# A change to a kernel

A Trainium2 kernel in Tile for eight cores. Each change is traced through the code before it is run; then its result is given, and at the end why.

## The inputs

From the reference program:

~~~python
kernel_name = 'mk_xattn_ffn_d1_seqx_r4_360664'
~~~

The reference program's inputs, by name, type and shape, before any split over the cores:

~~~text
x: bfloat16 [4, 512, 512]
ctx_1024: bfloat16 [4, 512, 256]
L0_xattn_Wq: bfloat16 [512, 512]
L0_xattn_bq: bfloat16 [512]
L0_xattn_Wk: bfloat16 [256, 512]
L0_xattn_bk: bfloat16 [512]
L0_xattn_Wv: bfloat16 [256, 512]
L0_xattn_bv: bfloat16 [512]
L0_xattn_Wkv_dca: bfloat16 [256, 1024]
L0_xattn_bkv_dca: bfloat16 [1024]
L0_xattn_qn_w: bfloat16 [32]
L0_xattn_qn_b: bfloat16 [32]
L0_xattn_kn_w: bfloat16 [32]
L0_xattn_kn_b: bfloat16 [32]
L0_xattn_kn_dca_w: bfloat16 [32]
L0_xattn_kn_dca_b: bfloat16 [32]
L0_xattn_Wo: bfloat16 [512, 512]
L0_xattn_bo: bfloat16 [512]
L0_ffn_Wr: bfloat16 [512, 7]
L0_ffn_br: bfloat16 [7]
L0_ffn_gate_bias: bfloat16 [7]
L0_ffn_Wup: bfloat16 [7, 512, 512]
L0_ffn_bup: bfloat16 [7, 512]
L0_ffn_Wgate: bfloat16 [7, 512, 512]
L0_ffn_bgate: bfloat16 [7, 512]
L0_ffn_Wdown: bfloat16 [7, 512, 512]
L0_ffn_bdown: bfloat16 [7, 512]
L0_ffn_Wsu: bfloat16 [512, 512]
L0_ffn_bsu: bfloat16 [512]
L0_ffn_Wsg: bfloat16 [512, 512]
L0_ffn_bsg: bfloat16 [512]
L0_ffn_Wsd: bfloat16 [512, 512]
L0_ffn_bsd: bfloat16 [512]
~~~

## The kernel

This version passes the check below. Parts that the changes do not touch are left out, as marked.

~~~python
import contextlib
import numpy as np
import ml_dtypes
import concourse.bass as bass
from concourse.libnrt import PhysicalAddress, TRN2_NUM_CORES_PER_NODE, get_dma_mask_from_physical, logical_to_physical_core_id
import concourse.tile as tile
from concourse import mybir
BF = mybir.dt.bfloat16
F32 = mybir.dt.float32
# ... lines 10 to 16 stand in the diff
        "ctx_1024": (("core_a", "core_b"), None, None),
    }
def _consts():
    p = np.arange(128)
    t = np.zeros((128, C_END), np.float32)
    t[:, C_ID:C_ID + 128] = np.eye(128)
    same = (p[:, None] // 32) == (p[None, :] // 32)
    t[:, C_CEN:C_CEN + 128] = np.eye(128) - same / 32.0
# ... lines 25 to 46 stand in the diff
                                         "bdown", "Wsu", "bsu", "Wsg", "bsg", "Wsd", "bsd")}
    with (
        tc.sbuf_pool(name="wts", bufs=1) as wp,
        tc.sbuf_pool(name="acts", bufs=1) as ap,
        tc.sbuf_pool(name="work", bufs=3) as kp,
        tc.psum_pool(name="ps", bufs=1) as pp,
    ):
        pre = tc.sbuf_pool(name="pre", bufs=1)
        pq = pre.__enter__()
        def big(dt=F32):
            return pp.tile([128, 2, 512], dt, name="big", tag="big", bufs=2)
        def one(shape=(128, 512), dt=F32):
            return pp.tile(list(shape), dt, name="one", tag="one", bufs=4)
        ubuf = [ap.tile([128, 4, 128], BF, name=f"ub{i}") for i in range(2)]
        sbuf = [ap.tile([128, 4, 128], BF, name=f"sb{i}") for i in range(2)]
        wz = ap.tile([128, 512], BF, name="wz")
        nc.vector.memset(wz[:], 0.0)
        wps = one()
        for _ in range(10):
            nc.tensor.matmul(wps[:], wz[:, 0:128], wz[:], start=True, stop=True)
        x_sb = ap.tile([128, 2, 512], BF, name="x_sb")
        y_sb = pq.tile([128, 4, 256], BF, name="y_sb")
        cst = wp.tile([128, C_EARLY], BF, name="cst")
        cst2 = wp.tile([128, C_END - C_EARLY], BF, name="cst2")
        wkv = wp.tile([128, 2, 1024], BF, name="wkv")
# ... lines 72 to 78 stand in the diff
        bd = wp.tile([8, 512], BF, name="bd")
        bo_row = wp.tile([1, 512], BF, name="bo_row")
        wr = wp.tile([128, 4, 16], BF, name="wr")
        rbr = wp.tile([2, 16], BF, name="rbr")
        kt = lambda a: a.rearrange("(k p) d -> p k d", p=128)
        bk_v = W["bk"].rearrange("(g hh two d) -> two g hh d", g=2, hh=4, two=2)
        bv_v = W["bv"].rearrange("(g hh two d) -> two g hh d", g=2, hh=4, two=2)
        nc.vector.memset(wr[:], 0.0)
        nc.vector.memset(rbr[:], 0.0)
        nc.vector.memset(rbr[0:1, 15:16], -3.0e38)
        big_loads = []
        def load(eng, out_ap, in_ap, behind=3):
            d = eng.dma_start(out=out_ap, in_=in_ap)
            if len(big_loads) >= behind:
                dep(tc, d, big_loads[-behind], True)
            big_loads.append(d)
        load(nc.sync, x_sb[:], x_rows(ins["x"]), 9)
        load(nc.scalar, cst[:], cst_d[:, 0:C_EARLY], 9)
        load(nc.sync, y_sb[:], kt(ins["ctx_1024"][0]), 9)
        for i in range(2):
            nc.gpsimd.dma_start(out=rows[4 + 2 * i:6 + 2 * i, :].rearrange("g (hh d) -> g hh d", hh=4),
                                in_=(bk_v, bv_v)[i][0])
# ... lines 101 to 115 stand in the diff
            nc.gpsimd.dma_start(out=rows2[2 * i:2 * i + 2, :].rearrange("g (hh d) -> g hh d", hh=4), in_=v[1])
        nc.gpsimd.dma_start(out=rows2[4:8, :], in_=W["bkv_dca"][512:1024].rearrange("(g p) -> g p", p=128))
        nc.gpsimd.dma_start(out=bo_row[:], in_=W["bo"].unsqueeze(0))
        nc.gpsimd.dma_start(out=wr[:, :, 0:7], in_=F["Wr"].rearrange("(k p) e -> p k e", p=128))
        for o, b in ((0, "br"), (8, "br")):
            nc.gpsimd.dma_start(out=rbr[0:1, o:o + 7], in_=F[b].unsqueeze(0))
        nc.gpsimd.dma_start(out=rbr[1:2, 8:15], in_=F["gate_bias"].unsqueeze(0))
        nc.gpsimd.dma_start(out=frows[0:28, :], in_=F["bup"].rearrange("e (g p) -> (e g) p", p=128))
        nc.gpsimd.dma_start(out=frows[28:32, :], in_=F["bsu"].rearrange("(g p) -> g p", p=128))
# ... lines 125 to 127 left out
        nc.gpsimd.dma_start(out=bd[7:8, :], in_=F["bsd"].unsqueeze(0))
        wall = [wp.tile([128, 8, 4, 512], BF, name=f"wall{j}") for j in range(3)]
        wu, wg, wdn = [[w[:, (e + 7) % 8] for e in range(8)] for w in wall]
        names = [("Wsu", "Wsg", "Wsd", 7)] + [("Wup", "Wgate", "Wdown", e) for e in range(7)]
        for cols in ((0, 1), (2,)):
            for nms in names:
                e = nms[3]
                for j in cols:
                    load(nc.sync, wall[j][:, e], kt(F[nms[j]] if e == 7 else F[nms[j]][e]))
        ident = cst[:, C_ID:C_ID + 128]
        cen = cst[:, C_CEN:C_CEN + 128]
# ... lines 139 to 159 stand in the diff
            nc.vector.bn_aggr(out=out2[:, 0:2], in_=st[:])
            nc.scalar.activation(out=out2[:, 2:3], in_=out2[:, 1:2], func=AF.Ln, bias=eps_ap)
            return nc.scalar.activation(out=out2[:, 3:4], in_=out2[:, 2:3], func=AF.Exp, scale=-0.5)
        yt = pq.tile([128, 2, 512], BF, name="yt")
        xnt = pq.tile([128, 4, 256], BF, name="xnt")
        s4s = []
        for t in range(2):
            s4 = kp.tile([128, 4], F32, name="s4")
            ln_stats(x_sb[:, t, :], eps[:, 0:1], s4)
            s4s.append(s4)
        for k in range(2):
            ps = one((128, 512), BF)
            for t in range(4):
                nc.tensor.transpose(ps[:, t * 128:(t + 1) * 128], y_sb[:, t, k * 128:(k + 1) * 128], ident)
            (nc.vector.tensor_copy if k else nc.scalar.copy)(out=yt[:, k, :], in_=ps[:])
        for t in range(2):
            s4 = s4s[t]
            xn = kp.tile([128, 512], BF, name="xn")
            ap_ins = nc.vector.tensor_scalar(out=xn[:], in0=x_sb[:, t, :], scalar1=s4[:, 0:1], scalar2=s4[:, 3:4],
                                             op0=OP.subtract, op1=OP.mult)
            ps = one((128, 4, 128), BF)
            for k in range(4):
                nc.tensor.transpose(ps[:, k, :], xn[:, k * 128:(k + 1) * 128], ident)
            nc.vector.tensor_copy(out=xnt[:, :, t * 128:(t + 1) * 128], in_=ps[:])
        rt = wp.tile([128, 12], F32, name="rt")
        ps = one((128, 12), BF)
        nc.tensor.transpose(ps[:], rows[:], ident[0:12, 0:12])
        nc.vector.tensor_copy(out=rt[:], in_=ps[:])
        bk_m = [rt[:, 4 + g:5 + g] for g in range(4)]
        wkv_h = wkv[:].rearrange("p k (h two d) -> p k h two d", two=2, d=32)
# ... lines 190 to 309 stand in the diff
        mask = ap.tile([128, 2, 8], BF, name="mask")
# ... lines 311 to 317 stand in the diff
            s = big()
            pt = kp.tile([128, 2, 512], BF, name="pt")
# ... lines 320 to 363 stand in the diff
            pa = pas[t]
            s4 = kp.tile([128, 4], F32, name="s4")
            ln_stats(pa[:], eps[:, 0:1], s4)
            for half in range(2):
                hs = slice(half * 256, (half + 1) * 256)
# ... lines 369 to 374 stand in the diff
            nc.vector.tensor_copy(out=xt2[:, :, t * 128:(t + 1) * 128], in_=ps[:])
        lok = ap.tile([128, 1], BF, name="lok")
# ... lines 377 to 389 stand in the diff
            pcs = pgc[:, 16:40].rearrange("p (a e) -> p a e", a=3)
            nc.tensor.matmul(pg, ones[0:2, :], rbr[:], start=True, stop=False)
            for k in range(4):
                nc.tensor.matmul(pg, xt2[:, k, t * 128:(t + 1) * 128], wr[:, k, :], start=False, stop=(k == 3))
            gt = kp.tile([128, 16], F32, name="gt")
            m8 = kp.tile([128, 8], F32, name="m8")
            mk = kp.tile([128, 8], F32, name="mk")
            zz = kp.tile([128, 8], F32, name="zz")
            sm = kp.tile([128, 3], F32, name="sm")
            nc.vector.tensor_copy(out=gt[:], in_=pg)
            nc.vector.max(out=m8[:], in_=gt[:, 8:16])
            nc.vector.tensor_scalar(out=mask[:, t, :], in0=gt[:, 8:16], scalar1=m8[:, 1:2], scalar2=None, op0=OP.is_ge)
            if t == 0:
                nc.tensor.matmul(pcs[:, 0, :], tri, mask[:, 0, :], start=True, stop=True)
            else:
                nc.tensor.matmul(pcs[:, 1, :], ones, mask[:, 0, :], start=True, stop=False)
                nc.tensor.matmul(pcs[:, 1, :], tri, mask[:, 1, :], start=False, stop=True)
                nc.tensor.matmul(pcs[:, 2, 7:8], ones, lok[:], start=True, stop=True)
                nc.tensor.matmul(pcs[:, 2, 0:7], ones, mask[:, 0, 0:7], start=True, stop=False)
                nc.tensor.matmul(pcs[:, 2, 0:7], ones, mask[:, 1, 0:7], start=False, stop=True)
            nc.vector.tensor_tensor(out=posm[:, t, :], in0=pcs[:, t, :], in1=mask[:, t, :], op=OP.mult)
            if t == 1:
                nc.vector.tensor_scalar(out=cnt[:, 0:7], in0=pcs[:, 2, 0:7], scalar1=1.0, scalar2=128.0, op0=OP.max,
                                        op1=OP.min)
                okc = kp.tile([128, 1], F32, name="okc")
                nc.vector.reduce_max(out=okc[:], in_=pcs[:, 2, 0:7], axis=AX.X)
                last_cnt[0] = nc.vector.scalar_tensor_tensor(out=cnt[:, 7:8], in0=okc[:], scalar=128.0, in1=pcs[:, 2, 7:8],
                                               op0=OP.is_le, op1=OP.mult)
            nc.vector.tensor_scalar(out=mk[:], in0=gt[:, 8:16], scalar1=m8[:, 1:2], scalar2=1.0, op0=OP.is_ge,
                                    op1=OP.subtract)
            nc.vector.scalar_tensor_tensor(out=zz[:], in0=mk[:], scalar=1e30, in1=gt[:, 0:8], op0=OP.mult, op1=OP.add)
            nc.vector.reduce_max(out=sm[:, 2:3], in_=zz[:], axis=AX.X, negate=True)
            ex = nc.scalar.activation(out=zz[:], in_=zz[:], func=AF.Exp, bias=sm[:, 2:3], accum_out=sm[:, 0:1])
            nc.vector.reciprocal(out=sm[:, 1:2], in_=sm[:, 0:1])
            nc.vector.tensor_scalar(out=prob[:, t, 0:7], in0=zz[:, 0:7], scalar1=sm[:, 1:2], scalar2=None, op0=OP.mult)
            nc.gpsimd.tensor_copy(out=pb[:, t, 0:7], in_=prob[:, t, 0:7])
            return ex
        def router_t(t):
            ps = one((8, 128), BF)
            nc.tensor.transpose(ps[:], pb[:, t, :], ident)
# ... lines 430 to 433 left out
        def up0(t):
            pu = one((128, 4, 128))
# ... lines 436 to 439 left out
            with tc.issue_after(last_cnt[0].ins) if t else contextlib.nullcontext():
                nc.vector.tensor_tensor(out=us[:, t], in0=pu[:],
                                        in1=frt[:, 28:32].unsqueeze(2).to_broadcast([128, 4, 128]), op=OP.add)
        def gate0(t, past=False):
            sl = kp.tile([128, 4, 128], BF, name="sl0")
            ph = one((128, 4, 128))
            for i in range(4):
                for k in range(4):
                    nc.tensor.matmul(ph[:, i, :], wg[0][:, k, i * 128:(i + 1) * 128], us[:, t, k, :],
                                     start=(k == 0), stop=(k == 3))
            with tc.issue_after(last_exp.ins) if not past else contextlib.nullcontext():
                for i in range(4):
                    nc.scalar.activation(out=sl[:, i, :], in_=ph[:, i, :], func=AF.Silu, bias=frt[:, 60 + i:61 + i])
            return nc.gpsimd.tensor_mul(out=gs[:, :, t * 128:(t + 1) * 128], in0=sl[:], in1=us[:, t])
        frt = wp.tile([128, 64], F32, name="frt")
        def biases():
# ... lines 456 to 502 stand in the diff
                            mybir.EngineType.Pool, mybir.EngineType.SP], min_val=0,
            max_val=128, skip_runtime_bounds_check_because="clamped to 1..128, or to 0..128, when it is written")
        *ns, fast = ns
        regs_of = {}
        for eng, name in ((nc.tensor, "pe"), (nc.vector, "dve"), (nc.scalar, "act")):
            regs = [eng.shape_register(i) for i in range(7)]
            shapes = [[(1, n)] for n in ns]
            if name == "act":
                regs += [eng.shape_register(7 + i) for i in range(7)]
                shapes += [[(1, n), (128, 4)] for n in ns]
            for i in range(0, len(regs), 4):
                eng.move_shape(regs[i:i + 4], shapes[i:i + 4])
            regs_of[name] = regs
        def sized(name, e, f, aps, kw):
            r = regs_of[name][e - 1]
            return f(**{k: a.shape_from_register(r) for k, a in aps.items()}, **kw)
        def exact_attention(xp):
            parts = ((0, 496), (496, 512))
            tm = xp.tile([128, 2, 512], BF, name="xtm")
# ... lines 522 to 529 stand in the diff
                    in1=cst[:, bass.ds(hh + C_B, 1)].unsqueeze(2).to_broadcast([128, 1, 128]), op=OP.mult)
                s = one()
                nc.tensor.matmul(s[:], qm[:], kT[:, bass.ds(g, 1), :], start=True, stop=True)
                mx = xp.tile([128, 2], F32, name="xmx")
                nl = xp.tile([128, 2], F32, name="xnl")
                p = xp.tile([128, 512], BF, name="xp")
                sc = 32 * float(32 ** -0.5)
                for j, (lo, hi) in enumerate(parts):
                    nc.vector.reduce_max(out=mx[:, j:j + 1], in_=s[:, lo:hi], axis=AX.X)
                nc.vector.tensor_scalar(out=mx[:], in0=mx[:], scalar1=-sc, scalar2=None, op0=OP.mult)
                for j, (lo, hi) in enumerate(parts):
                    nc.scalar.activation(out=p[:, lo:hi], in_=s[:, lo:hi], func=AF.Exp, scale=sc,
                                         bias=mx[:, j:j + 1], accum_out=nl[:, j:j + 1])
                nc.vector.reciprocal(out=nl[:], in_=nl[:])
                for j, (lo, hi) in enumerate(parts):
                    nc.vector.tensor_scalar(out=p[:, lo:hi], in0=p[:, lo:hi], scalar1=nl[:, j:j + 1], scalar2=None,
                                            op0=OP.mult)
                ps = one((128, 4, 128), BF)
                for kt in range(4):
                    nc.tensor.transpose(ps[:, kt, :], p[:, kt * 128:(kt + 1) * 128], ident)
                pT = xp.tile([128, 4, 128], BF, name="xpT")
                nc.vector.tensor_copy(out=pT[:], in_=ps[:])
                po = one((128, 32))
                for j, v in enumerate(vh):
                    nc.tensor.matmul(po[:], pT[:, min(j, 3), :], v, start=(j == 0), stop=(j == 4))
                nc.vector.tensor_copy(out=tm[:].rearrange("p t d -> p (t d)")[:, bass.ds(i * 32, 32)], in_=po[:])
            for t in range(2):
                pc = one((128, 4, 128))
                for g in range(4):
                    nc.tensor.matmul(pc[:, g, :], tm[:, t, g * 128:(g + 1) * 128], ident, start=True, stop=True)
                nc.vector.tensor_tensor(out=ctxt[:, t], in0=pc[:],
                                        in1=bvt[:].unsqueeze(2).to_broadcast([128, 4, 128]), op=OP.add)
                residual(t)
                for g in range(4):
                    project(t, g)
        def exact_ffn(xp):
            for t in range(2):
                acc = one()
                nc.tensor.matmul(acc[:], probT[:, t * 128:(t + 1) * 128], bd[:], start=True, stop=True)
                nc.vector.tensor_tensor(out=x1[:, t, :], in0=acc[:], in1=x1[:, t, :], op=OP.add)
            with tc.For_i(0, 8) as e:
# ... lines 571 to 573 left out
                for w, src, dst, col in ((wall[0], xt2, u, 0), (wall[1], u, h, 32)):
                    ph = big()
                    pv = ph[:].rearrange("p a (b n) -> p (a b) n", b=2)
                    for i in range(4):
                        for k in range(4):
                            nc.tensor.matmul(pv[:, i, :], w[:, bass.ds(e, 1), k, i * 128:(i + 1) * 128], src[:, k, :],
                                             start=(k == 0), stop=(k == 3))
                    nc.vector.tensor_tensor(out=dst[:], in0=pv, in1=frt[:, bass.ds(col + 4 * e, 4)].unsqueeze(
                        2).to_broadcast([128, 4, 256]), op=OP.add)
                nc.scalar.activation(out=s[:], in_=h[:], func=AF.Silu)
                nc.vector.tensor_mul(out=s[:], in0=s[:], in1=u[:])
                for t in range(2):
                    acc = one()
                    for k in range(4):
                        nc.tensor.matmul(acc[:], s[:, k, t * 128:(t + 1) * 128], wall[2][:, bass.ds(e, 1), k, :],
                                         start=(k == 0), stop=(k == 3))
                    nc.vector.scalar_tensor_tensor(out=x1[:, t, :], in0=acc[:], scalar=prob[:, t, bass.ds(e, 1)],
                                                   in1=x1[:, t, :], op0=OP.mult, op1=OP.add)
            for a in (posm, prob, pb, probT, us, gs):
                nc.vector.memset(a[:], 0.0)
        up0(1)
        pre.__exit__(None, None, None)
        with tc.If(fast < 128, name="exact"):
            with tc.sbuf_pool(name="exact", bufs=1) as xp:
# ... lines 598 to 603 stand in the diff
                exact_ffn(xp)
        junk = wp.tile([1, 1], F32, name="junk")
        to_silu = nc.scalar.activation(out=junk[:], in_=posm[0:1, 0, 0:1], func=AF.Silu)
        ffn = tc.sbuf_pool(name="ffn", bufs=2, reuse_waits="tile")
        fp = ffn.__enter__()
        selTs, gTs, sels = {}, {}, {}
        xbuf = [fp.tile([128, 4, 128], BF, name=f"xb{i}", bufs=1) for i in range(2)]
        pss = fp.tile([128, 8], F32, name="pss", bufs=1)
        def gather(e):
            sel = fp.tile([128, 2, 128], BF, name=f"sel{e}", bufs=1)
            for t in range(2):
                nc.vector.tensor_scalar(out=sel[:, t, :], in0=iota, scalar1=posm[:, t, e - 1:e], scalar2=None,
                                        op0=OP.is_equal)
            px = one((128, 4, 128))
# ... lines 618 to 626 left out
        def back(e):
            sel = sels[e]
            px = big()
            for t in range(2):
                nc.tensor.matmul(px[:, 0, t * 128:(t + 1) * 128], sel[:, t, :], ident, start=True, stop=True)
            for t in range(2):
                nc.tensor.matmul(px[:, 0, 256:257], sel[:, t, :], pb[:, t, e - 1:e], start=(t == 0), stop=(t == 1))
            selT = fp.tile([128, 2, 128], BF, name=f"selT{e}", bufs=1)
            nc.scalar.copy(out=selT[:].rearrange("p t n -> p (t n)"), in_=px[:, 0, 0:256])
            nc.vector.tensor_copy(out=pss[:, e:e + 1], in_=px[:, 0, 256:257])
            selTs[e] = selT
        def up(e):
            col = 4 * (e - 1)
            pu = one((128, 4, 128))
# ... lines 641 to 644 left out
            for i in range(4):
                sized("dve", e, nc.vector.tensor_scalar, dict(out=ubuf[e % 2][:, i, :], in0=pu[:, i, :]),
                      dict(scalar1=frt[:, col + i:col + i + 1], scalar2=None, op0=OP.add))
        def gate(e):
            col = 32 + 4 * (e - 1)
            ph = one((128, 4, 128))
# ... lines 651 to 654 left out
            if True:
                for i in range(4):
                    sized("act", e, nc.scalar.activation, dict(out=sbuf[e % 2][:, i, :], in_=ph[:, i, :]),
                          dict(func=AF.Silu, bias=frt[:, col + i:col + i + 1]))
            gT = fp.tile([128, 4, 128], BF, name=f"gT{e}", bufs=1)
# ... lines 660 to 675 left out
        mine = [ap.tile(s, BF, name=f"mine{i}") for i, s in enumerate(shapes)]
        every = [fp.tile([128, 7, s[1] * 256], BF, name=f"every{i}", bufs=1) for i, s in enumerate(shapes)]
# ... lines 678 to 680 left out
        def base(acc, t, c, first):
            cs = slice(c * 256, (c + 1) * 256)
            ts = slice(t * 128, (t + 1) * 128)
            nc.tensor.matmul(acc, probT[:, ts], bd[:, cs], start=first, stop=False, skip_group_check=True)
            for k in range(4):
                nc.tensor.matmul(acc, gs[:, k, ts], wdn[0][:, k, cs], start=False, stop=False, skip_group_check=True)
        def down(e0, c):
            es = [e for e in (e0, e0 + 1) if e < 8]
            pe = big()
            for i, e in enumerate(es):
# ... lines 691 to 693 left out
            eo = fp.tile([128, 512], BF, name="eo", bufs=4)
            for i, e in enumerate(es):
                dst, src = eo[:, i * 256:(i + 1) * 256], pe[:, 0, i * 256:(i + 1) * 256]
                if i == 0:
                    nc.scalar.mul(out=dst, in_=src, mul=pss[:, e:e + 1])
                else:
                    nc.vector.tensor_scalar(out=dst, in0=src, scalar1=pss[:, e:e + 1], scalar2=None, op0=OP.mult)
            return [(e, eo[:, i * 256:(i + 1) * 256]) for i, e in enumerate(es)]
        def scatter(acc, t, eos):
            for e, eo in eos:
                nc.tensor.matmul(acc, selTs[e][:, t, :], eo, start=False, stop=(e == 7), skip_group_check=True)
        acc = one((128, 2, 256))
# ... lines 706 to 714 left out
        accs = [one((128, 256)) for _ in range(2)]
# ... lines 716 to 718 left out
        nc.vector.tensor_tensor(out=mine[0][:], in0=acc[:], in1=x1[:, :, 0:256], op=OP.add)
# ... lines 720 to 723 left out
        for t in range(2):
            scatter(accs[t][:], t, eos)
            nc.vector.tensor_tensor(out=mine[1 + t][:, 0, :], in0=accs[t][:], in1=x1[:, t, 256:512], op=OP.add)
# ... lines 727 to 739 left out
        for i, (ts, cs) in enumerate(((slice(0, 2), slice(0, 256)), (slice(0, 1), slice(256, 512)),
                                      (slice(1, 2), slice(256, 512)))):
# ... lines 742 to 755 left out
def _ap(h):
    return h[tuple(slice(None) for _ in h.shape)]
~~~

## The check

Each version is built for the chip and then run in the instruction-level simulator with its race detector on. The run must end, and the outputs must be finite and agree with the reference within bounds. A version can fail by a data race, a semaphore race, a deadlock, NaN or inf, wrong values, a read of memory that it has not written, or a refusal by the build. The simulator fills memory that was never written with NaN and refuses most reads of bytes that still belong to an earlier tile. Tile gives a tile its slot at its first write; tiles of one tag take their slots in the order in which the code first writes them, while other ready work may be reordered; a deadlock over slots is found when the kernel is built. The race detector takes semaphore waits and drains, with what follows from them, as order. Queue order serves between TensorE's matmuls and transposes, except in the row-tile case below; on another engine it does not order a compute instruction's write after an earlier compute instruction's read, whatever the distance. It also counts as data races, when nothing orders them, two engines on one PSUM bank and 32-partition quadrant, reads included; two matmuls from different row tiles of one tiling mode into one bank and quadrant; and two Pool instructions in which different Q7 cores both read or both write the same 16 partitions, the cores being counted from each operand's start partition. A wait on an engine's compute instruction covers its earlier compute instructions. Most reads of SBUF or PSUM bytes last written under another tensor's name are refused, padding included.

## Change 1, to the kernel above

~~~diff
--- before.py
+++ after.py
@@ -10,7 +10,7 @@
 AF = mybir.ActivationFunctionType
 OP = mybir.AluOpType
 AX = mybir.AxisListType
-C_ID, C_CEN, C_B, C_MASK, C_EARLY, C_TRI, C_ONE, C_IOTA, C_END = 0, 128, 256, 272, 274, 274, 402, 530, 658
+C_ID, C_CEN, C_B, C_EARLY, C_MASK, C_TRI, C_ONE, C_IOTA, C_END = 0, 128, 256, 260, 260, 324, 452, 580, 708
 def input_shard_spec():
     return {
         "x": (("core_a", "core_b"), "hbm", None),
@@ -25,22 +25,15 @@
     t[:, C_TRI:C_TRI + 128] = p[:, None] <= p[None, :]
     t[:, C_ONE:C_ONE + 128] = 1.0
     t[:, C_IOTA:C_IOTA + 128] = p[None, :] + 1
-    for g in range(2):
-        for h in range(8):
-            t[:, C_B + g * 8 + h] = ((p // 32 + 4 * g) == h) / 32.0
-    t[:, C_MASK] = p < 112
-    t[:, C_MASK + 1] = p >= 112
-    e = np.zeros((8, 256), np.float32)
-    for g in range(2):
-        for m in range(128):
-            e[4 * g + m // 32, g * 128 + m] = 1.0
-    return t.astype(ml_dtypes.bfloat16), e.astype(ml_dtypes.bfloat16)
+    for h in range(4):
+        t[:, C_B + h] = (p // 32 == h) / 32.0
+    t[:, C_MASK:C_MASK + 32] = (p < 112)[:, None]
+    t[:, C_MASK + 32:C_MASK + 64] = (p >= 112)[:, None]
+    return t.astype(ml_dtypes.bfloat16)
 def kernel(tc, ins, outs):
     nc = tc.nc
     out = outs[0]
-    cst_np, exp_np = _consts()
-    cst_d = nc.inline_tensor(cst_np, name="cst_tab")
-    exp_d = nc.inline_tensor(exp_np, name="exp_tab")
+    cst_d = nc.inline_tensor(_consts(), name="cst_tab")
     W = {k: _ap(ins["L0_xattn_" + k]) for k in ("Wq", "bq", "Wk", "bk", "Wv", "bv", "Wkv_dca", "bkv_dca",
                                           "qn_w", "qn_b", "kn_w", "kn_dca_w", "Wo", "bo")}
     F = {k: _ap(ins["L0_ffn_" + k]) for k in ("Wr", "br", "gate_bias", "Wup", "bup", "Wgate", "bgate", "Wdown",
@@ -72,7 +65,6 @@
         wd = wp.tile([128, 2, 1024], BF, name="wd")
         wq = wp.tile([128, 4, 512], BF, name="wq")
         wo = wp.tile([128, 4, 512], BF, name="wo")
-        etab = pq.tile([8, 256], BF, name="etab")
         rows = wp.tile([12, 128], BF, name="rows")
         rows2 = wp.tile([12, 128], BF, name="rows2")
         frows = wp.tile([64, 128], BF, name="frows")
@@ -101,15 +93,15 @@
         nc.gpsimd.dma_start(out=rows[8:12, :], in_=W["bkv_dca"][0:512].rearrange("(g p) -> g p", p=128))
         nc.gpsimd.dma_start(out=rows[0:4, :], in_=W["bq"].rearrange("(g p) -> g p", p=128))
         load(nc.scalar, wkv[:, :, 0:512], kt(W["Wk"]), 9)
-        load(nc.sync, wq[:], kt(W["Wq"]), 9)
+        load(nc.sync, wq[:, :, 0:256], kt(W["Wq"][:, 0:256]), 9)
         load(nc.scalar, wd[:, :, 0:512], kt(W["Wkv_dca"][:, 0:512]), 9)
         nc.scalar.preload_act_table_set("natural_log_exp_and_others")
-        load(nc.sync, wkv[:, :, 512:1024], kt(W["Wv"]), 4)
-        nc.gpsimd.dma_start(out=etab[:], in_=exp_d[:, :])
         for i, b in ((8, "qn_b"), (9, "kn_w"), (10, "kn_dca_w"), (11, "qn_w")):
             nc.gpsimd.dma_start(out=rows2[i:i + 1, :].rearrange("a (r d) -> a r d", r=4),
                                 in_=W[b].unsqueeze(0).unsqueeze(0).to_broadcast([1, 4, 32]))
-        load(nc.sync, wd[:, :, 512:1024], kt(W["Wkv_dca"][:, 512:1024]), 4)
+        load(nc.sync, wkv[:, :, 512:1024], kt(W["Wv"]), 9)
+        load(nc.sync, wd[:, :, 512:1024], kt(W["Wkv_dca"][:, 512:1024]), 5)
+        load(nc.sync, wq[:, :, 256:512], kt(W["Wq"][:, 256:512]), 4)
         load(nc.sync, cst2[:], cst_d[:, C_EARLY:C_END], 4)
         load(nc.sync, wo[:], kt(W["Wo"]), 4)
         for i, v in enumerate((bk_v, bv_v)):
@@ -139,21 +131,16 @@
         tri = cst2[:, C_TRI - C_EARLY:C_TRI - C_EARLY + 128]
         ones = cst2[:, C_ONE - C_EARLY:C_ONE - C_EARLY + 128]
         iota = cst2[:, C_IOTA - C_EARLY:C_IOTA - C_EARLY + 128]
-        cmask = cst[:, C_MASK:C_MASK + 2]
+        cmask = cst2[:, C_MASK - C_EARLY:C_MASK - C_EARLY + 64].rearrange("p (m c) -> p m c", m=2)
         eps = wp.tile([128, 2], F32, name="eps")
         nc.vector.memset(eps[:, 0:1], 1e-5)
         nc.vector.memset(eps[:, 1:2], 1e-6)
-        ym3 = pq.tile([128, 2, 128], BF, name="ym3")
-        yd3 = pq.tile([128, 2, 128], BF, name="yd3")
-        nc.vector.memset(ym3[:], 0.0)
-        nc.vector.memset(yd3[:], 0.0)
         prob = ap.tile([128, 2, 8], F32, name="prob")
         pb = ap.tile([128, 2, 8], BF, name="pb")
         nc.vector.memset(prob[:], 1.0)
         nc.vector.memset(pb[:], 1.0)
-        v012 = ap.tile([128, 3, 16, 33], BF, name="v012")
-        v3 = ap.tile([128, 16, 66], BF, name="v3")
-        nc.vector.memset(v012[:, :, :, 32:33], 1.0)
+        v012 = ap.tile([128, 3, 16, 32], BF, name="v012")
+        v3 = ap.tile([128, 2, 16, 32], BF, name="v3")
         def ln_stats(src, eps_ap, out2):
             st = kp.tile([128, 6], F32, name="st")
             nc.vector.bn_stats(out=st[:], in_=src)
@@ -190,120 +177,115 @@
         wk = pq.tile([128, 2, 512], BF, name="wk")
         with tc.issue_after(ap_ins.ins):
             for half in range(2):
-                nc.vector.tensor_copy(
+                (nc.gpsimd if half else nc.vector).tensor_copy(
                     out=wk[:, :, half * 256:(half + 1) * 256].rearrange("p k (h d) -> p k h d", d=32),
                     in_=wkv_h[:, :, half * 8:(half + 1) * 8, 0, :])
-        rawk = pq.tile([128, 4, 512], BF, name="rawk")
-        rawq = pq.tile([128, 4, 256], BF, name="rawq")
-        ck = pq.tile([128, 4, 512], BF, name="ck")
-        cq = pq.tile([128, 4, 256], BF, name="cq")
-        sqk = pq.tile([128, 4, 512], BF, name="sqk")
-        sqq = pq.tile([128, 4, 256], BF, name="sqq")
+        raw = pq.tile([128, 4, 768], BF, name="raw")
+        ckq = pq.tile([128, 4, 768], BF, name="ckq")
+        sq = pq.tile([128, 4, 768], BF, name="sq")
         kT = ap.tile([128, 4, 512], BF, name="kT")
         qT = ap.tile([128, 4, 256], BF, name="qT")
-        nc.vector.tensor_copy(out=ym3[:, :, 0:112], in_=yt[:, :, 384:496])
-        nc.vector.tensor_copy(out=yd3[:, :, 112:128], in_=yt[:, :, 496:512])
-        nc.vector.tensor_copy(out=v3[:, :, 32:33], in_=cmask[:, 0:1].unsqueeze(1).to_broadcast([128, 16, 1]))
-        nc.vector.tensor_copy(out=v3[:, :, 65:66], in_=cmask[:, 1:2].unsqueeze(1).to_broadcast([128, 16, 1]))
         def raw_k(g, act):
-            sl = slice(g * 128, (g + 1) * 128)
             ps = one()
             for k in range(2):
-                nc.tensor.matmul(ps[:, 0:496], wk[:, k, sl], yt[:, k, 0:496], start=(k == 0), stop=(k == 1))
+                nc.tensor.matmul(ps[:, 0:496], wk[:, k, g * 128:(g + 1) * 128], yt[:, k, 0:496], start=(k == 0),
+                                 stop=(k == 1))
             if act:
-                nc.scalar.activation(out=rawk[:, g, 0:496], in_=ps[:, 0:496], func=AF.Identity, bias=bk_m[g])
+                nc.scalar.activation(out=raw[:, g, 0:496], in_=ps[:, 0:496], func=AF.Identity, bias=bk_m[g])
             else:
-                nc.vector.tensor_scalar(out=rawk[:, g, 0:496], in0=ps[:, 0:496], scalar1=bk_m[g], scalar2=None,
+                nc.vector.tensor_scalar(out=raw[:, g, 0:496], in0=ps[:, 0:496], scalar1=bk_m[g], scalar2=None,
                                         op0=OP.add)
-        def raw_q(half):
-            ps = one((128, 2, 256))
-            for i in range(2):
-                g = 2 * half + i
-                for k in range(4):
-                    nc.tensor.matmul(ps[:, i, :], wq[:, k, g * 128:(g + 1) * 128], xnt[:, k, :], start=(k == 0),
-                                     stop=(k == 3))
-            nc.vector.tensor_tensor(out=rawq[:, 2 * half:2 * half + 2, :], in0=ps[:],
-                                    in1=rt[:, 2 * half:2 * half + 2].unsqueeze(2).to_broadcast([128, 2, 256]),
-                                    op=OP.add)
+        def raw_q(g):
+            ps = one((128, 256))
+            for k in range(4):
+                nc.tensor.matmul(ps[:], wq[:, k, g * 128:(g + 1) * 128], xnt[:, k, :], start=(k == 0), stop=(k == 3))
+            nc.vector.tensor_scalar(out=raw[:, g, 512:768], in0=ps[:], scalar1=rt[:, g:g + 1], scalar2=None,
+                                    op0=OP.add)
         def raw_dca():
             ps = one((128, 4, 16))
             for g in range(4):
                 for k in range(2):
                     nc.tensor.matmul(ps[:, g, :], wd[:, k, g * 128:(g + 1) * 128], yt[:, k, 496:512],
                                      start=(k == 0), stop=(k == 1))
-            nc.vector.tensor_tensor(out=rawk[:, :, 496:512], in0=ps[:],
+            nc.vector.tensor_tensor(out=raw[:, :, 496:512], in0=ps[:],
                                     in1=rt[:, 8:12].unsqueeze(2).to_broadcast([128, 4, 16]), op=OP.add)
-        def center_k(half):
-            hs = slice(2 * half, 2 * half + 2)
-            psc = big()
-            for i in range(2):
-                nc.tensor.matmul(psc[:, i, :], cen, rawk[:, 2 * half + i, :], start=True, stop=True)
-            nc.scalar.copy(out=ck[:, hs, :], in_=psc[:])
-            (nc.gpsimd if half else nc.vector).tensor_mul(out=sqk[:, hs, :], in0=ck[:, hs, :], in1=ck[:, hs, :])
-        def center_q(half):
-            hs = slice(2 * half, 2 * half + 2)
-            psc = one((128, 2, 256))
-            nc.tensor.matmul(psc[:], cen, rawq[:, hs, :], start=True, stop=True)
-            nc.scalar.copy(out=cq[:, hs, :], in_=psc[:])
-            (nc.gpsimd if half else nc.vector).tensor_mul(out=sqq[:, hs, :], in0=cq[:, hs, :], in1=cq[:, hs, :])
-        lnv = pq.tile([8, 768], F32, name="lnv")
-        rstd = [pq.tile([8, 768], BF, name=f"rstd{i}") for i in range(2)]
-        def inv_std(half):
-            for lo, hi, sq in ((0, 512, sqk), (512, 768, sqq)):
-                st = one((128, hi - lo))
-                for i in range(2):
-                    nc.tensor.matmul(st[0:8, :], cst[:, C_B + 8 * i:C_B + 8 * i + 8], sq[:, 2 * half + i, :],
-                                     start=(i == 0), stop=(i == 1))
-                nc.scalar.activation(out=lnv[:, lo:hi], in_=st[0:8, :], func=AF.Ln, bias=eps[0:8, 1:2])
-                nc.scalar.activation(out=rstd[half][:, lo:hi], in_=lnv[:, lo:hi], func=AF.Exp, scale=-0.5)
+        def two_parts(early):
+            if early:
+                b = big()
+                return b, b[:, 0, :], b[:, 1, 0:256]
+            return None, one()[:], one((128, 256))[:]
+        def center(g, early):
+            b, pk, pv = two_parts(early)
+            nc.tensor.matmul(pk, cen, raw[:, g, 0:512], start=True, stop=True)
+            nc.tensor.matmul(pv, cen, raw[:, g, 512:768], start=True, stop=True)
+            if early:
+                nc.scalar.copy(out=ckq[:, g, :], in_=b[:].rearrange("p a n -> p (a n)")[:, 0:768])
+            else:
+                nc.scalar.copy(out=ckq[:, g, 0:512], in_=pk)
+                nc.vector.tensor_copy(out=ckq[:, g, 512:768], in_=pv)
+            (nc.vector if early else nc.gpsimd).tensor_mul(out=sq[:, g, :], in0=ckq[:, g, :], in1=ckq[:, g, :])
+        rstd = [pq.tile([128, 6, 128], BF, name=f"rstd{g}") for g in range(4)]
+        def inv_std(g, early):
+            st = one((128, 6, 4))
+            for i in range(6):
+                nc.tensor.matmul(st[:, i, :], sq[:, g, i * 128:(i + 1) * 128], cst[:, C_B:C_B + 4], start=True,
+                                 stop=True)
+            lnv = kp.tile([128, 6, 4], F32, name="lnv")
+            nc.scalar.activation(out=lnv[:], in_=st[:], func=AF.Ln, bias=eps[:, 1:2])
+            r = kp.tile([128, 6, 4], BF, name="r")
+            nc.scalar.activation(out=r[:], in_=lnv[:], func=AF.Exp, scale=-0.5)
+            (nc.vector if early else nc.gpsimd).tensor_copy(
+                out=rstd[g][:].rearrange("p i (h d) -> p (i h) d", h=4),
+                in_=r[:].rearrange("p i h -> p (i h)").unsqueeze(2).to_broadcast([128, 24, 32]))
         rt2 = wp.tile([128, 12], F32, name="rt2")
         bvt = wp.tile([128, 4], F32, name="bvt")
+        cmf = wp.tile([128, 2], F32, name="cmf")
         def vectors2():
             ps = one((128, 12), BF)
             nc.tensor.transpose(ps[:], rows2[:], ident[0:12, 0:12])
             nc.vector.tensor_copy(out=rt2[:], in_=ps[:])
             nc.gpsimd.tensor_add(out=bvt[:], in0=rt2[:, 0:4], in1=rt2[:, 4:8])
             nc.gpsimd.tensor_copy(out=wr[:, :, 8:15], in_=wr[:, :, 0:7])
-        def expand(g):
-            et = etab[:, (g % 2) * 128:(g % 2) * 128 + 128]
-            r = rstd[g // 2]
-            ps = one()
-            nc.tensor.matmul(ps[:], et, r[:, 0:512], start=True, stop=True)
+            nc.gpsimd.tensor_copy(out=cmf[:], in_=cmask[:, :, 0])
+        def expand(g, early):
+            _, pk, pv = two_parts(early)
+            for i in range(6):
+                dst = pk[:, i * 128:(i + 1) * 128] if i < 4 else pv[:, (i - 4) * 128:(i - 3) * 128]
+                nc.tensor.matmul(dst, rstd[g][:, i, :], ident, start=True,
+                                 stop=True)
+            nc.vector.scalar_tensor_tensor(out=qT[:, g, :], in0=pv, scalar=rt2[:, 11:12], in1=ckq[:, g, 512:768],
+                                           op0=OP.mult, op1=OP.mult)
             for lo, hi, w in ((0, 496, 9), (496, 512, 10)):
-                nc.vector.scalar_tensor_tensor(out=kT[:, g, lo:hi], in0=ps[:, lo:hi], scalar=rt2[:, w:w + 1],
-                                               in1=ck[:, g, lo:hi], op0=OP.mult, op1=OP.mult)
-            ps = one((128, 256))
-            nc.tensor.matmul(ps[:], et, r[:, 512:768], start=True, stop=True)
-            nc.vector.scalar_tensor_tensor(out=qT[:, g, :], in0=ps[:], scalar=rt2[:, 11:12], in1=cq[:, g, :],
-                                           op0=OP.mult, op1=OP.mult)
+                nc.vector.scalar_tensor_tensor(out=kT[:, g, lo:hi], in0=pk[:, lo:hi], scalar=rt2[:, w:w + 1],
+                                               in1=ckq[:, g, lo:hi], op0=OP.mult, op1=OP.mult)
             nc.vector.tensor_scalar(out=qT[:, g, :], in0=qT[:, g, :], scalar1=rt2[:, 8:9], scalar2=None, op0=OP.add)
-        def value(t):
-            ps = one()
+        def value(t, half, act):
+            ps = one((128, 8, 32))
+            hs = slice(8 * half, 8 * half + 8)
             for k in range(2):
-                if t < 4:
-                    lhs = yt[:, k, t * 128:(t + 1) * 128] if t < 3 else ym3[:, k, :]
-                    nc.tensor.matmul(ps[:], lhs, wkv_h[:, k, :, 1, :], start=(k == 0), stop=(k == 1))
-                else:
-                    nc.tensor.matmul(ps[:], yd3[:, k, :], wd[:, k, 512:1024], start=(k == 0), stop=(k == 1))
-            dst = v012[:, t, :, 0:32] if t < 3 else (v3[:, :, 0:32] if t == 3 else v3[:, :, 33:65])
-            src = ps[:].rearrange("p (h d) -> p h d", d=32)
-            (nc.vector.tensor_copy if t < 3 else nc.scalar.copy)(out=dst, in_=src)
+                rhs = wkv_h[:, k, hs, 1, :] if t < 4 else wd[:, k, 512 + 256 * half:768 + 256 * half]
+                nc.tensor.matmul(ps[:], yt[:, k, min(t, 3) * 128:min(t, 3) * 128 + 128], rhs, start=(k == 0),
+                                 stop=(k == 1))
+            if t < 3:
+                (nc.scalar.copy if act else nc.vector.tensor_copy)(out=v012[:, t, hs, :], in_=ps[:])
+            elif act:
+                nc.scalar.mul(out=v3[:, t - 3, hs, :], in_=ps[:], mul=cmf[:, t - 3:t - 2])
+            else:
+                nc.vector.tensor_scalar(out=v3[:, t - 3, hs, :], in0=ps[:], scalar1=cmf[:, t - 3:t - 2], scalar2=None,
+                                        op0=OP.mult)
         raw_k(0, True)
-        raw_k(1, True)
         raw_q(0)
         raw_dca()
-        center_k(0)
+        center(0, True)
+        raw_k(1, True)
         raw_q(1)
-        center_q(0)
-        raw_k(2, False)
         vectors2()
-        inv_std(0)
-        raw_k(3, False)
-        center_q(1)
-        center_k(1)
-        expand(0)
-        for t in range(5):
-            value(t)
+        inv_std(0, True)
+        center(1, True)
+        for t in range(3):
+            value(t, 0, True)
+        expand(0, True)
+        inv_std(1, True)
         x1 = ap.tile([128, 2, 512], F32, name="x1")
         xn2 = ap.tile([128, 2, 512], BF, name="xn2")
         xt2 = ap.tile([128, 4, 256], BF, name="xt2")
@@ -311,7 +293,8 @@
         probT = ap.tile([8, 256], BF, name="probT")
         posm = ap.tile([128, 2, 8], F32, name="posm")
         cnt = ap.tile([128, 8], mybir.dt.int32, name="cnt")
-        lall = ap.tile([128, 2, 4, 8], F32, name="lall")
+        rlim = ap.tile([128, 256], F32, name="rlim")
+        nc.gpsimd.memset(rlim[:], 0.0)
         ctxt = ap.tile([128, 2, 4, 128], BF, name="ctxt")
         pos, tms, pas = {}, {}, {}
         def scores(t, g, pr):
@@ -320,44 +303,43 @@
             for kt in range(4):
                 for j in range(2):
                     b = 32 * (2 * pr + j)
-                    nc.tensor.matmul(s[:, j, kt * 128:(kt + 1) * 128],
-                                     kT[b:b + 32, g, kt * 128:(kt + 1) * 128],
+                    nc.tensor.matmul(s[:, j, kt * 128:(kt + 1) * 128], kT[b:b + 32, g, kt * 128:(kt + 1) * 128],
                                      qT[b:b + 32, g, t * 128:(t + 1) * 128], start=True, stop=True)
             nc.scalar.activation(out=pt[:], in_=s[:], func=AF.Exp, scale=float(32 ** -0.5))
             return pt
         def weigh(t, g, pr, pt):
             if pr == 0:
-                pos[t, g] = one()
+                pos[t, g] = one((128, 4, 128))
             po = pos[t, g]
-            for j in range(2):
-                hh = 2 * pr + j
-                h = 4 * g + hh
-                nc.tensor.matmul(po[:, 66 * hh:66 * hh + 66], pt[:, j, 384:512], v3[:, h, :], start=True, stop=False)
-                for kt in range(3):
-                    nc.tensor.matmul(po[:, 66 * hh:66 * hh + 33], pt[:, j, kt * 128:(kt + 1) * 128],
-                                     v012[:, kt, h, :], start=False, stop=(kt == 2))
+            for kt in range(4):
+                jobs = [(0, lambda h: v012[:, kt, h, :] if kt < 3 else v3[:, 0, h, :]),
+                        (1, lambda h: ones[:, 0:32] if kt < 3 else cmask[:, 0, :])]
+                if kt == 3:
+                    jobs += [(2, lambda h: v3[:, 1, h, :]), (3, lambda h: cmask[:, 1, :])]
+                for c, lhs in jobs:
+                    for j in range(2):
+                        hh = 2 * pr + j
+                        nc.tensor.matmul(po[32 * hh:32 * hh + 32, c, :], lhs(4 * g + hh),
+                                         pt[:, j, kt * 128:(kt + 1) * 128], start=(kt == 0 and c == 0),
+                                         stop=(kt == 3), skip_group_check=True)
             if pr == 0:
                 return
-            pov = po[:, 0:264].rearrange("p (h m d) -> p h m d", h=4, m=2)
-            rl = kp.tile([128, 4, 2], F32, name="rl")
-            nc.vector.reciprocal(out=rl[:].unsqueeze(3), in_=pov[:, :, :, 32:33])
-            tm = kp.tile([128, 2, 4, 32], BF, name="tm")
-            nc.vector.tensor_tensor(out=tm[:].rearrange("p m h d -> p h m d"), in0=pov[:, :, :, 0:32],
-                                    in1=rl[:].unsqueeze(3).to_broadcast([128, 4, 2, 32]), op=OP.mult)
-            nc.vector.tensor_copy(out=lall[:, t, g, :].rearrange("p (h m) -> p h m", m=2).unsqueeze(3),
-                                  in_=pov[:, :, :, 32:33])
-            tms[t, g] = tm
+            pov = po[:].rearrange("p (m c) q -> p m c q", m=2)
+            rr = kp.tile([128, 2, 128], F32, name="rr", bufs=2)
+            nc.vector.reciprocal(out=rr[:], in_=pov[:, :, 1, :])
+            tm = kp.tile([128, 2, 128], F32, name="tm", bufs=2)
+            nc.vector.tensor_tensor(out=tm[:], in0=pov[:, :, 0, :], in1=rr[:], op=OP.mult)
+            nc.vector.scalar_tensor_tensor(out=ctxt[:, t, g, :], in0=tm[:, 0, :], scalar=bvt[:, g:g + 1],
+                                           in1=tm[:, 1, :], op0=OP.add, op1=OP.add)
+            rf = rr[:].rearrange("p m q -> p (m q)")
+            rc = kp.tile([128, 256], F32, name="rc", bufs=2)
+            nc.gpsimd.tensor_scalar(out=rc[:], in0=rf, scalar1=1e-15, scalar2=1e15, op0=OP.max, op1=OP.min)
+            nc.gpsimd.tensor_tensor(out=rc[:], in0=rf, in1=rc[:], op=OP.subtract)
+            nc.gpsimd.tensor_add(out=rlim[:], in0=rlim[:], in1=rc[:])
         def residual(t):
             pas[t] = one()
             nc.tensor.matmul(pas[t][:], ident, x_sb[:, t, :], start=True, stop=False)
             nc.tensor.matmul(pas[t][:], ones[0:1, :], bo_row[:], start=False, stop=False)
-        def context(t, g):
-            po = pos[t, g]
-            for m in range(2):
-                nc.tensor.matmul(po[:, 264:392], tms[t, g][:, m].rearrange("p h d -> p (h d)"), ident,
-                                 start=(m == 0), stop=(m == 1))
-            nc.vector.tensor_scalar(out=ctxt[:, t, g, :], in0=po[:, 264:392], scalar1=bvt[:, g:g + 1], scalar2=None,
-                                    op0=OP.add)
         def project(t, g):
             nc.tensor.matmul(pas[t][:], ctxt[:, t, g, :], wo[:, g, :], start=False, stop=(g == 3))
         def norm2(t):
@@ -369,6 +351,7 @@
                 nc.vector.tensor_scalar(out=xn2[:, t, hs], in0=pa[:, hs], scalar1=s4[:, 0:1],
                                         scalar2=s4[:, 3:4], op0=OP.subtract, op1=OP.mult)
             nc.scalar.copy(out=x1[:, t, :], in_=pa[:])
+        def norm2_t(t):
             ps = one((128, 4, 128), BF)
             for k in range(4):
                 nc.tensor.transpose(ps[:, k, :], xn2[:, t, k * 128:(k + 1) * 128], ident)
@@ -377,13 +360,9 @@
         for b in ubuf + sbuf:
             nc.gpsimd.memset(b[:], 0.0)
         def in_range():
-            lr = lall[:].rearrange("p t g h -> p (t g h)")
-            ge = kp.tile([128, 64], F32, name="ge")
-            le = kp.tile([128, 64], F32, name="le")
-            nc.gpsimd.tensor_scalar(out=ge[:], in0=lr, scalar1=1e-15, scalar2=None, op0=OP.is_ge)
-            nc.gpsimd.tensor_scalar(out=le[:], in0=lr, scalar1=1e15, scalar2=None, op0=OP.is_le)
-            nc.gpsimd.tensor_mul(out=ge[:], in0=ge[:], in1=le[:])
-            nc.vector.tensor_reduce(out=lok[:], in_=ge[:], axis=AX.X, op=OP.min)
+            lim = kp.tile([128, 1], F32, name="lim")
+            nc.vector.reduce_sum(out=lim[:], in_=rlim[:], axis=AX.X)
+            nc.vector.tensor_scalar(out=lok[:], in0=lim[:], scalar1=0.0, scalar2=None, op0=OP.is_equal)
         def router(t):
             pgc = one((128, 40))
             pg = pgc[:, 0:16]
@@ -456,47 +435,51 @@
             ps = one((128, 64), BF)
             nc.tensor.transpose(ps[:], frows[:], ident[0:64, 0:64])
             nc.vector.tensor_copy(out=frt[:], in_=ps[:])
-        def warm(po):
-            for _ in range(4):
-                nc.tensor.matmul(po[:, 392:512], wz[:, 0:128], wz[:, 0:120], start=False, stop=False,
-                                 skip_group_check=True)
-        groups = [(0, 0), (0, 1), (1, 0), (0, 2), (0, 3), (1, 1), (1, 2), (1, 3)]
-        pairs = [(t, g, pr) for t, g in groups for pr in range(2)]
-        todo = {i: [] for i in range(-1, 16)}
+        groups = [(0, 0), (1, 0), (0, 1), (0, 2), (0, 3), (1, 1), (1, 2), (1, 3)]
+        chunks = [(t, g, pr) for t, g in groups for pr in range(2)]
+        todo = {i: [] for i in range(16)}
         def at(i, f, *a):
             todo[i].append(lambda: f(*a))
-        at(-1, expand, 1)
-        at(1, inv_std, 1)
-        at(2, residual, 0)
-        at(3, expand, 2)
-        at(5, expand, 3)
+        at(0, expand, 1, True)
+        at(0, raw_k, 2, False)
+        at(0, raw_q, 2)
+        at(1, center, 2, False)
+        at(1, raw_k, 3, False)
+        at(1, raw_q, 3)
+        at(2, inv_std, 2, False)
+        at(2, center, 3, False)
+        at(3, expand, 2, False)
+        at(3, inv_std, 3, False)
+        for t in range(5):
+            at(4 if t < 3 else 5, value, t, 1, t % 2 == 0)
+        at(5, expand, 3, False)
         at(6, biases)
-        for m, (t, g) in enumerate(groups[:-1]):
-            at(2 * m + 3, context, t, g)
-            if t == 0:
-                at(2 * m + 3, project, t, g)
+        at(8, residual, 0)
+        for g in range(3):
+            at(9, project, 0, g)
+        at(11, project, 0, 3)
         at(11, norm2, 0)
         at(12, residual, 1)
         at(12, project, 1, 0)
+        at(13, norm2_t, 0)
         at(13, project, 1, 1)
-        at(13, router, 0)
+        at(14, router, 0)
         at(14, up0, 0)
         at(15, project, 1, 2)
         at(15, router_t, 0)
-        pts = {0: scores(*pairs[0])}
-        for i, p in enumerate(pairs):
-            for f in todo[i - 1]:
+        pts = {i: scores(*chunks[i]) for i in range(2)}
+        for t in (3, 4):
+            value(t, 0, True)
+        for i, p in enumerate(chunks):
+            if i + 2 < 16:
+                pts[i + 2] = scores(*chunks[i + 2])
+            weigh(*p, pts.pop(i))
+            for f in todo[i]:
                 f()
-            if i + 1 < len(pairs):
-                pts[i + 1] = scores(*pairs[i + 1])
-            weigh(*p, pts.pop(i))
-            warm(pos[p[0], p[1]])
-        for f in todo[15]:
-            f()
-        context(1, 3)
         project(1, 3)
+        norm2(1)
+        norm2_t(1)
         in_range()
-        norm2(1)
         last_exp = router(1)
         _, ns = nc.values_load_multi_w_load_instructions(
             cnt[0:1, 0:8], [mybir.EngineType.PE, mybir.EngineType.Activation, mybir.EngineType.DVE,
@@ -522,8 +505,8 @@
             with tc.For_i(0, 32) as i:
                 t, h = i // 16, i % 16
                 g, hh = h // 4, h % 4
-                vh = [v012[:, kt, bass.ds(h, 1), 0:32] for kt in range(3)]
-                vh += [v3[:, bass.ds(h, 1), lo:lo + 32] for lo in (0, 33)]
+                vh = [v012[:, kt, bass.ds(h, 1), :] for kt in range(3)]
+                vh += [v3[:, m, bass.ds(h, 1), :] for m in range(2)]
                 qm = xp.tile([128, 128], BF, name="xqm")
                 nc.vector.tensor_tensor(
                     out=qm[:].unsqueeze(1), in0=qT[:, bass.ds(g, 1), bass.ds(t * 128, 128)],
@@ -598,6 +581,7 @@
                 exact_attention(xp)
                 for t in range(2):
                     norm2(t)
+                    norm2_t(t)
                 for t in range(2):
                     last_exp = router(t)
                     router_t(t)
~~~

### Trace

1. Inventory, in diff order.
 - Constants: `C_MASK` moves into `cst2` and becomes 64 wide. `C_B` shrinks to 4 columns and `exp_tab` goes.
 - Loads: `wq` is loaded in two column halves; the `Wv`/`Wkv_dca` loads are reordered; `etab` is dropped.
 - `cmask` becomes a [128,2,32] view. `ym3`/`yd3` go; `v012` and `v3` lose their ones columns.
 - Half of `wk` is copied by Pool. `raw`, `ckq`, `sq` are merged [128,4,768] tiles.
 - `center`, `inv_std`, `expand`, `value` are rewritten on tags `big`, `one`, `lnv`, `r`, plus `cmf`.
 - `lall` becomes `rlim`. `weigh` writes a transposed context; `context` and `warm` go. `norm2` is split and `in_range` rewritten.
 - The schedule is new, with scores two chunks ahead. The exact path has new `v3` indices and calls `norm2_t`.

2. Constants. `cst` holds 0..260 and `cst2` holds 260..708, 448 columns, matching `cst_d[:, C_EARLY:C_END]`. The mask sits at `cst2` 0..64, TRI at 64, ONE at 192, IOTA at 320, ending at 448. The exact path reads `hh + C_B` with hh 0..3, so columns 256..259, all in `cst`. The ranges agree.

3. Loads. `load` makes each load depend only on an earlier entry of `big_loads`, so no cycle can form. The columns 0:256 and 256:512 cover `wq`. `raw_q(2)` reads 256:384, written by the later load that precedes it in code.

4. Front end. Is every column of `raw` written before `center(0, True)`? `raw_k` writes 0:496, `raw_dca` writes 496:512 for all four g, and `raw_q(0)` writes 512:768. All three are called first. `center` fills 512+256 columns of `big`, and the copy reads exactly `[:, 0:768]`. For late groups `pk` and `pv` are separate `one` tiles, hence separate banks, so ACT reading one and DVE the other do not meet.

5. `inv_std`. The output `st[:, i, :]` is [128 tokens, 4 heads], from lhsT `sq` [128 features, 128 tokens] and rhs `cst` [128,4]. Six blocks cover 768 columns. The broadcast write to `rstd[g]`, "p i (h d) -> p (i h) d", has steps 128 = 4·32, so it merges to 24 rows of 32. `expand` multiplies `rstd[g][:, i, :]` by `ident`, giving [feature, token]: i=0..3 into `pk`, 4 and 5 into `pv`. Each `scalar_tensor_tensor` has a single PSUM input.

6. `value`. Half 0 takes heads 0..7, half 1 takes 8..15; `wd` uses 512:768 or 768:1024. For t=3 and t=4 both use `yt[..., 384:512]`, then scale by `cmf` column 0 (p<112) or 1 (p>=112), so the masking follows the projection on the key partition. `cmf` is written in `vectors2`, called earlier, from the loaded `cst2`. Its Pool operands are in SBUF, so they are legal there.

7. `weigh`, PSUM bits. Chunk 0 (pr=0): hh=0 and 1 write partitions 0:32 and 32:64. Does a later `start` wipe an open sum in the same bank? The start is `kt == 0 and c == 0`, once per hh, and it is the first matmul into that quadrant. The Trainium skill's PSUM page says a first matmul clears the 2 KiB bank only over the quadrants it writes, and that a matmul without it overwrites where the bit is clear. So c=1 at kt=0 overwrites columns 128:256 and adds at kt=1..3; c=2 and c=3, met only at kt=3, overwrite 256:512. pr=1 does the same in quadrants 64 and 96 without clearing the lower two. Four blocks of 128 fp32 fill one bank.

8. Row tiles in `weigh`. Every lhsT spans 128 partitions, so all share one row tile and only column tiles differ. The tensor-engine page lets the output's start partition give the column tile at 0/32/64/96. `scores` keeps K=32 row tiles in separate banks by j, and a reused slot waits for the `Exp` read.

9. Meaning. `pov[:, m, 0]` is the value and `pov[:, m, 1]` the denominator, on partition hh·32+d. `ones[:, 0:32]` and `cmask[:, 0, :]` replicate the denominator on all 32 partitions. `ctxt` comes out as [feature, token], the lhsT that `project` takes. `bvt` holds one value per feature, so adding it per partition is right.

10. Range check. `rlim` is zeroed by Pool before any add. Within 1e-15..1e15 the clamp returns `rf` unchanged and the difference is 0; the sum is 0 and `lok` is 1 on all partitions, so `pcs[:, 2, 7:8]` gives 128 as before. All Pool operands start at partition 0, so the same core serves the same partitions.

11. Schedule by hand. Chunks 0,1 are (0,0); 2,3 (1,0); 4,5 (0,1); 6,7 (0,2); 8,9 (0,3); then (1,1), (1,2), (1,3). `scores(4)` is issued at i=2, after `expand(1)` in todo 0. `scores(6)` at i=4 follows `expand(2)` in todo 3; `scores(8)` at i=6 follows `expand(3)` in todo 5. `weigh(6)` is the first reader of half 1, and `value` runs at 4 and 5. `project(0, 3)` at 11 follows chunk 9, `project(1, 1)` at 13 follows chunk 11, and `project(1, 3)` follows the loop. No read precedes its write.

12. Slots. `pt` has 3: at trip i, chunks i, i+1, i+2 are live, and trip i+1's new tile reuses the one `weigh(i)` finished. `big` has 2: each scores tile is released by its own `Exp`, which needs nothing later. `one` has 4: at todo 2, `pos[1,0]` is held while `inv_std` takes 1 and `center` 2, totalling 4. At trip 14 `pos[1,3]`, `pas[1]`, the router tile and `pu` make 4, and the latter two drain on their own. Neither the router tile's release nor `pu`'s depends on a later first write.

13. SBUF at the peak of `pre`, in bytes. `wts` about 119616; `acts` about 36608, taking 2048 each for `us`, `gs` and the `mine` tiles; `work` about 19872 with `rr`, `tm`, `rc` at 2048 each; `pre` 32768. Sum 208864 against about 208 KiB: about 4,000 spare. The `ffn` pool replaces `pre`; its printed tiles come to some 34.8 KB of about 36.9 KB left, if `every` follows two-plus-one-plus-one shapes. Parts of it are left out, so that total cannot be closed.

14. Exact path. `v012[:, kt, ds(h,1), :]` and `v3[:, m, ds(h,1), :]` give five 32-wide operands, matching `min(j, 3)` and `stop=(j == 4)`. `norm2_t` refills `xt2` after `norm2`, before `router`.

15. Weighing. The riskiest new access is the four-column-block accumulation in `po`; `start=(kt == 0 and c == 0)`, with one quadrant per hh, closes it. What remains is the unclosed `ffn` space total and effects of left-out lines. The expectation is a pass.

Verdict before the run: it passes the check (chance of passing: 80 in 100).

### Result

The version passed the check.

## Why change 1 passed

A near version read memory that it had not written, or went out of bounds:

~~~text
concourse.bass_interp.WorkerFailure: Worker process crashed during simulation: 1 (exit code 1), 2 (exit code 1), 3 (exit code 1), 4 (exit code 1), 5 (exit code 1), 6 (exit code 1), 7 (exit code 1), 8 (exit code 1)
Worker 1 raised RuntimeError: Attempt to read data for sbuf tensor v3_213 (id: 33) accessed memory that's uninitialized
(The other workers' errors are in this exception's `raised`, and on stderr.)
~~~

From that version to this one:

~~~diff
--- before.py
+++ after.py
@@ -441,6 +441,4 @@
         def at(i, f, *a):
             todo[i].append(lambda: f(*a))
-        at(0, value, 3, 0, True)
-        at(0, value, 4, 0, True)
         at(0, expand, 1, True)
         at(0, raw_k, 2, False)
@@ -471,4 +469,6 @@
         at(15, router_t, 0)
         pts = {i: scores(*chunks[i]) for i in range(2)}
+        for t in (3, 4):
+            value(t, 0, True)
         for i, p in enumerate(chunks):
             if i + 2 < 16:
~~~

The easiest place to break is the first trip of the chunk loop. `weigh(0, 0, 0, pt)` has no branch that skips `v3`: at `kt == 3` it multiplies by `v3[:, 0, h, :]` and then by `v3[:, 1, h, :]`, for heads 0 and 1.

Of half 0, the front-end calls fill only `v012`, through `for t in range(3): value(t, 0, True)`. The line that keeps it right is `for t in (3, 4): value(t, 0, True)`, placed before `for i, p in enumerate(chunks)`.

The near version put the same two calls in `todo[0]`. The loop runs `weigh(*p, pts.pop(i))` and only then `for f in todo[i]`, so chunk 0 read `v3` before any code had written it. Its message, "sbuf tensor v3_213 ... accessed memory that's uninitialized", names that tensor; it names no instruction, but only chunk 0's matmuls read `v3` ahead of the calls in `todo[0]`. Tile draws a dependency from earlier writes in the traced code, so a later write cannot supply the earlier read. The rule comes from the code's order and the message.

Half 1 is safe: `v3` is written in `todo[5]` and first read by chunk 6, (0, 2). The passing run settles nothing about the chip.

The trace in hindsight. The forecast was right. Step 11 decided it, but only for half 1: "`weigh(6)` is the first reader of half 1, and `value` runs at 4 and 5". Its closing words "No read precedes its write" also cover half 0 of `v3`, whose two calls before the loop the step never listed, although that is where the near version broke. Step 13 recounts to 208864 bytes, with about 4,000 spare. Its `ffn` total rested on left-out lines; the build of the passing version settles that it fits.

To carry over. When a software-pipelined loop runs deferred work after each trip's consumer, check that every operand of the first trip's consumer, here the last key tile's `v3`, is written before the loop rather than in the first deferred list.
